# A change to a kernel

A Trainium2 kernel in raw Bass. Each change is traced through the code before it is run; then its result is given, and at the end why.

## The inputs

The reference program's inputs, by name, type and shape:

~~~text
L0_attn_x: float32 [1, 2048, 128]
L0_attn_W_dq: float32 [128, 32]
L0_attn_W_uq: float32 [32, 128]
L0_attn_W_dkv: float32 [128, 32]
L0_attn_W_uk: float32 [32, 128]
L0_attn_W_uv: float32 [32, 128]
L0_attn_W_o: float32 [128, 128]
L0_ffn_weight: float32 [128, 128]
L0_ffn_bias: float32 [128]
L0_ffn_delta_w: float32 [128, 4]
L0_ffn_delta_act: float32 [1]
L1_attn_w_qkv: float32 [128, 192]
L1_attn_w_o: float32 [128, 128]
L1_ffn_expert_sel: float32 [16, 128]
L1_ffn_keys: float32 [16, 128, 32]
L1_ffn_values: float32 [16, 32, 128]
L1_ffn_route_scale: float32 [1]
~~~

## The kernel

This version passes the check below. Parts that the changes do not touch are left out, as marked.

~~~python
from contextlib import ExitStack
import numpy as np
import concourse.bass as bass
from concourse import mybir
F32 = mybir.dt.float32
BF16 = mybir.dt.bfloat16
I32 = mybir.dt.int32
U32 = mybir.dt.uint32
ALU = mybir.AluOpType
ACT = mybir.ActivationFunctionType
AX = mybir.AxisListType
P = 128
D = 128
T = 2048
NT = T // P
CH = 4
NC = NT // CH
C = CH * P
H = 16
DK = D // H
QUAD = 4
NQ = H // QUAD
QKW = (H + NQ) * DK
E = 16
EH = 32
TOPK = 4
BLK = 32
NB = D // BLK
LORA = 32
SPLIT = 6 * DK
PAIR = 2 * SPLIT
MROWS = 3
SCALE = 1.0 / float(np.sqrt(DK))
MASKED = -1e30
LN_EPS = 1e-5
L2_EPS = 1e-10
TINY = 1e-30
ROUND = 1.5 * 2.0 ** 22
UNITS = sum(2 * j + 2 for j in range(NC))
EXPS = QUAD * UNITS
STEPS = [(slot, j) for slot in range(2) for j in range(NC)]
STAGED = 16 * 2 * QUAD
LEAD = 5
PREP0 = ["stats", "root_a", "quant", "quant_t", "quant_tc", "ffn", "add_ffn", "root", "norm", "norm_t", "norm_tc", "down", "down_c", "up",
         "split", "spill"]
ATT_OUT = ["att_t", "att_tc", "att_o", "add_att"]
FFN = ["root", "quant", "quant_t", "quant_tc", "ffn", "add_ffn"]
MOE = ["root", "norm", "norm_t", "norm_tc", "logits", "sigmoid", "gates", "experts", "add"]
PREP1 = ["root", "norm", "norm_t", "norm_tc", "qkv", "qkv_c", "square", "root_qk", "rope", "qk_t", "split", "spill"]
def staged(*parts):
    return [(tag, stage) for tag, stages in parts for stage in stages]
BETWEEN = staged(("out0", ATT_OUT), ("mid", FFN), ("moe0", MOE), ("prep1", PREP1))
AFTER = staged(("out1", ATT_OUT), ("moe1", MOE))
def skewed(stages):
    for slot in range(len(stages) + NC - 1):
        for c in range(NC):
            if 0 <= slot - c < len(stages):
                yield stages[slot - c], c
def unit_blocks(j, u):
    if u < 2 * j:
        return [(2 * u, 0, 0), (2 * u + 1, 0, C)]
    if u == 2 * j:
        return [(CH * j, 0, 0), (CH * j + 1, P, C)]
    return [(CH * j + 2, 2 * P, 0), (CH * j + 3, 3 * P, 2 * P)]
def unit_width(j, u):
    _, first, at = unit_blocks(j, u)[1]
    return at + C - first
def subunits(k):
    return [(u, h) for u in range(2 * STEPS[k][1] + 2) for h in range(QUAD)]
def at_step(k):
    return sum(len(subunits(a)) for a in range(k))
def ring_plan(i):
    last = at_step(len(STEPS))
    plan = [[] for _ in range(last + 2)]
    if i == 0:
        seq = []
        for k, (_, j) in enumerate(STEPS):
            for n in range(QUAD * CH * (j + 1)):
                if k >= 1 and n == 2:
                    seq.append(("rows", k - 1))
                seq.append(("max", k, n))
        seq.append(("rows", len(STEPS) - 1))
        at, done = 0, seq.index(("rows", 0)) + 1 + 5
        plan[0] = seq[:done]
        for k in range(1, len(STEPS)):
            until, target = at_step(k) - LEAD, seq.index(("rows", k)) + 1
            part = seq[done:target]
            for n in range(until - at):
                plan[at + n + 1] += part[len(part) * n // (until - at):len(part) * (n + 1) // (until - at)]
            at, done = until, target
    for k in range(len(STEPS)):
        plan[at_step(k + 1) + QUAD + 2 if k + 1 < len(STEPS) else last + 1].append(("out", k))
    return plan
PLAN = [ring_plan(i) for i in range(2)]
RING = [[entry for part in plan for entry in part] for plan in PLAN]
def ring_entries(i, n):
    first = sum(len(part) for part in PLAN[i][:n + 1])
    return range(first, first + len(PLAN[i][n + 1]))
def build(nc, x_in, w_dq, w_uq, w_dkv, w_uk, w_uv, w_o0, w_q4, b_q4, delta_w, delta_a, w_qkv, w_o1,
          sel_t, keys, values, route, rope, out):
    ctx = ExitStack()
    with ctx:
        def sb(name, shape, dt=F32):
            return ctx.enter_context(nc.sbuf_tensor(name, shape, dt))
        def sem(name):
            return ctx.enter_context(nc.semaphore(name))
        def sems(tag, names):
            return {n: sem(f"{tag}_{n}") for n in names}
        X = sb("X", [P, NT, D])
        Y = sb("Y", [P, NT, D])
        YT = sb("YT", [P, T])
# ... lines 112 to 125 left out
        ga = sb("ga", [P, 1])
        wqkv = sb("wqkv", [P, QKW + NQ * DK])
        selt = sb("selt", [P, E])
        keys_s = sb("keys_s", [P, E * EH])
# ... lines 130 to 133 left out
        ident = sb("ident", [P, P])
        identb = sb("identb", [P, P], BF16)
        tri = sb("tri", [P, 2, P])
        trib = sb("trib", [P, 2, P], BF16)
        amax = sb("amax", [P, NT])
        scale = sb("scale", [P, NT])
# ... lines 140 to 145 left out
        VN = sb("VN", [P, NT, D])
        qkv_s = sb("qkv_s", [P, NC, CH, QKW])
        ss = sb("ss", [P, NC, CH * (H + NQ)])
        QS = sb("QS", [P, 2, QUAD, T], BF16)
        KS = sb("KS", [P, 2, 2, T], BF16)
        VS = sb("VS", [P, 2, QUAD, NT, 32])
        PT = sb("PT", [P, 2, QUAD, 2 * C])
        OS = sb("OS", [P, 2, C])
        ON = sb("ON", [P, NT, D])
        rden = sb("rden", [P, 2, CH, QUAD])
        mxp = sb("mxp", [P, QUAD, CH, NC])
        negm = sb("negm", [P, QUAD, CH])
        mrest = sb("mrest", [P, QUAD, CH])
# ... lines 159 to 171 left out
        ST = [ctx.enter_context(nc.psum_tensor(f"ST{i}", [P, 2 * C], F32)) for i in range(2)]
        ST2 = ctx.enter_context(nc.psum_tensor("ST2", [P, 2 * C], F32))
        PS = [ctx.enter_context(nc.psum_tensor(f"PS{i}", [P, C], F32)) for i in range(2)]
        bank = [b[:, C * a:C * (a + 1)] for b in ST + [ST2] for a in range(2)] + [b[:, :] for b in PS]
        PO = PS[0]
        st_bufs = [ST, ST + [ST2]]
        ring_banks = [[bank[4], bank[5], bank[7]], [bank[7]]]
        scratch = nc.dram_tensor("split_scratch", [2, 6, P, T], BF16).ap()
        Q_SPILL = [(0, 3, 0, 0), (3, 2, 1, 0), (5, 1, 2, 0)]
        K_SPILL = [(0, 3, 0, 1), (3, 2, 0, 1), (5, 1, 0, 1)]
        s_x = [sem(f"x_loaded{c}") for c in range(NC)]
        s_w4 = sem("ffn_weight_loaded")
        s_w = sem("weights_loaded")
# ... lines 185 to 198 left out
        sem_of = {"out0": sems("out0", ATT_OUT), "out1": sems("out1", ATT_OUT), "mid": sems("mid", FFN + ["stats"]),
                  "moe0": sems("moe0", moe_names), "moe1": sems("moe1", moe_names), "prep1": p1}
        att = [sems(f"att{i}", ["staged0", "staged1", "v_staged", "st_ready", "exp_done", "pv_done", "po_ready", "po_copied",
                                "ring_ready", "ring_done", "mx_red", "mparts",
                                "m_staged0", "m_staged1", "rden"]) for i in range(2)]
        s_out = sem("output_stored")
        block = ctx.enter_context(nc.Block())
        def tiles(c):
            return slice(CH * c, CH * (c + 1))
        def chunk(c):
            return slice(C * c, C * (c + 1))
        def sums_copy(eng, copy, i, it, k):
            eng.wait_ge(att[i]["pv_done"], it * (2 * UNITS) + at_step(k + 1) // QUAD)
            if k >= 2:
                eng.wait_ge(att[i]["ring_ready"], it * len(RING[i]) + RING[i].index(("out", k - 2)) + 1)
            copy(OS[:, k % 2, :], PO[:, :]).then_inc(att[i]["po_copied"], 1)
        @block.sync
        def _(sp):
            xv = x_in.rearrange("b (t p) d -> p (b t) d", p=P)
            for dst, src in ((w4[:, :], w_q4), (dw[:, :], delta_w),
                             (da[:, :], delta_a.unsqueeze(0).broadcast_to([P, 1]))):
                sp.dma_start(dst, src).then_inc(s_w4, 16)
            for c in range(NC):
                sp.dma_start(X[:, tiles(c), :], xv[:, tiles(c), :]).then_inc(s_x[c], 16)
            for dst, src in (
                (bias[:, :], b_q4.unsqueeze(0)), (wdown[:, 0:LORA], w_dq), (wdown[:, LORA:2 * LORA], w_dkv),
                (wup[0:LORA, 0, :], w_uq), (wup[LORA:2 * LORA, 0, :], w_uk), (wup[LORA:2 * LORA, 1, :], w_uv),
# ... lines 226 to 229 left out
            ):
                sp.dma_start(dst, src).then_inc(s_w, 16)
            def spill(s, krows, c):
                sp.wait_ge(s["split"], c + 1)
                for a, n, rows in ((0, P, Q_SPILL), (1, krows, K_SPILL)):
                    for row, k, part, step in rows:
                        src = split[0:n, a, part:part + k, chunk(c)] if step else \
                            split[0:n, a, part, chunk(c)].unsqueeze(1).broadcast_to([n, k, C])
                        sp.dma_start(scratch[a, row:row + k, 0:n, chunk(c)].rearrange("s p t -> p s t"),
                                     src).then_inc(s["spill"], 16)
            def stage(i, g):
                slot = g % 2
                if g >= 2:
                    sp.wait_ge(att[i]["pv_done"], UNITS * (g - 1))
                for h in range(QUAD):
                    r0, pair = SPLIT * (h % 2), h // 2
                    q0 = (QUAD * g + h) * DK
                    k0 = q0 if i == 0 else g * DK
                    sp.dma_start(QS[r0:r0 + SPLIT, slot, h, :],
                                 scratch[0, :, q0:q0 + DK, :]).then_inc(att[i][f"staged{slot}"], 16)
                    sp.dma_start(KS[r0:r0 + SPLIT, slot, pair, :],
                                 scratch[1, :, k0:k0 + DK, :]).then_inc(att[i][f"staged{slot}"], 16)
            def stage_max(g, j):
                n = NC * g + j
                sp.wait_ge(att[0]["ring_done"], len(RING[0]) * (g // 2) + RING[0].index(("rows", n % len(STEPS))) + 1)
                for h in range(QUAD):
                    m = MROWS * CH
                    sp.dma_start(QS[PAIR:PAIR + MROWS, g % 2, h, chunk(j)],
                                 mrows[m * h:m * (h + 1), n % 2, :]).then_inc(att[0][f"m_staged{n % 2}"], 16)
            for c in range(NC):
                spill(a0, P, c)
            sp.wait_ge(a0["spill"], 16 * 6 * NC)
            sp.wait_ge(s_slots, 1)
            stage(0, 0)
            stage(0, 1)
            for g in range(NQ):
                for j in range(NC):
                    if g >= 1 and g + 1 < NQ and j == 1:
                        stage(0, g + 1)
                    stage_max(g, j)
            for c in range(NC):
                spill(p1, NQ * DK, c)
            sp.wait_ge(p1["spill"], 16 * 6 * NC)
            for g in range(NQ):
                stage(1, g)
            ov = out.rearrange("b (t p) d -> p (b t) d", p=P)
            for c in range(NC):
                sp.wait_ge(sem_of["moe1"]["add"], c + 1)
                sp.dma_start(ov[:, tiles(c), :], X[:, tiles(c), :]).then_inc(s_out, 16)
            sp.wait_ge(s_out, 16 * NC)
        @block.gpsimd
        def _(pool):
            nc.gpsimd.memset(ident[:, :], 0.0)
            nc.gpsimd.memset(tri[:, :, :], 0.0)
            nc.gpsimd.memset(ones[:, :], 1.0)
            nc.gpsimd.memset(mpad[:, :], 0.0)
            nc.gpsimd.iota(iota[:, :], pattern=[[1, E]], base=0, channel_multiplier=0,
                           allow_small_or_imprecise_dtypes=True).then_inc(s_setup, 1)
            pool.wait_ge(s_setup, 1)
            nc.gpsimd.affine_select(out=ident[:, :], in_=ident[:, :], compare_op=ALU.not_equal, fill=1.0,
                                    base=0, pattern=[[-1, P]], channel_multiplier=1).then_inc(s_masks, 1)
            nc.gpsimd.affine_select(out=tri[:, 0, :], in_=tri[:, 0, :], compare_op=ALU.is_ge, fill=MASKED,
                                    base=0, pattern=[[1, P]], channel_multiplier=-1).then_inc(s_masks, 1)
            nc.gpsimd.affine_select(out=tri[:, 1, :], in_=tri[:, 1, :], compare_op=ALU.is_ge, fill=MASKED,
                                    base=0, pattern=[[-1, P]], channel_multiplier=1).then_inc(s_masks, 1)
            nc.gpsimd.memset(VS[:, :, :, :, :], 1.0)
            nc.gpsimd.memset(QS[:, :, :, :], 0.0)
            nc.gpsimd.memset(KS[:, :, :, :], 1.0).then_inc(s_slots, 1)
            pool.wait_ge(s_slots, 1)
            def stage_v(i, g, slot):
                for h in range(QUAD):
                    v0 = g * (QUAD * DK) + h * DK if i == 0 else g * DK
                    nc.gpsimd.tensor_copy(VS[:, slot, h, :, 0:DK],
                                          VN[:, :, bass.ds(v0, DK)]).then_inc(att[i]["v_staged"], 1)
            for i, s in ((0, a0), (1, p1)):
                pool.wait_ge(s["v_c"] if i == 0 else s["qkv_c"], NC)
                for g in range(NQ):
                    if g >= 2:
                        pool.wait_ge(att[i]["pv_done"], UNITS * (g - 1))
                    stage_v(i, g, g % 2)
        @block.tensor
        def _(pe):
            mm = nc.tensor.matmul
            def transposes(src, b, s, before, name, c):
                pe.wait_ge(before, c + 1)
                if c >= 1:
                    pe.wait_ge(s[name + "c"], c)
                for t in range(CH):
                    last = nc.tensor.transpose(bank[b][:, P * t:P * (t + 1)], src(CH * c + t), ident[:, :])
                last.then_inc(s[name], 1)
            def quant_matmul(b, s, c):
                pe.wait_ge(s["quant_tc"], c + 1)
                if c == 0:
                    pe.wait_ge(s_w4t, 1)
                else:
                    pe.wait_ge(s["add_ffn"], c)
                for t in range(CH):
                    o = bank[b][:, P * t:P * (t + 1)]
                    n = CH * c + t
                    mm(o, YT[:, P * n:P * (n + 1)], w4t[:, :], start=True, stop=False)
                    last = mm(o, ones[:, :], bias[:, :], start=False, stop=True)
                last.then_inc(s["ffn"], 1)
            def att_out(i, stg, c):
# ... lines 333 to 335 left out
                if stg == "att_o":
# ... lines 337 to 339 left out
                    for t in range(CH):
                        n = CH * c + t
                        last = mm(bank[1][:, P * t:P * (t + 1)], YT[:, P * n:P * (n + 1)], wo[:, i, :],
                                  start=True, stop=True)
                    last.then_inc(s["att_o"], 1)
            def experts(s, stg, c):
                if stg == "norm_t":
                    transposes(lambda n: Y[:, n, :], 0, s, s["norm"], "norm_t", c)
                if stg == "logits":
                    pe.wait_ge(s["norm_tc"], c + 1)
                    if c >= 1:
                        pe.wait_ge(s["sigmoid"], c)
                    for t in range(CH):
                        n = CH * c + t
                        last = mm(bank[7][:, E * t:E * (t + 1)], YT[:, P * n:P * (n + 1)], selt[:, :],
                                  start=True, stop=True)
                    last.then_inc(s["logits"], 1)
                if stg == "experts":
                    def hidden(n):
                        if n >= 2:
                            pe.wait_ge(s["gated"], n - 1)
                        mm(bank[2 + n % 2], YT[:, P * n:P * (n + 1)], keys_s[:, :], start=True,
                           stop=True).then_inc(s["hidden"], 1)
                    def hidden_t(n):
                        pe.wait_ge(s["gated"], n + 1)
                        if n >= 2:
                            pe.wait_ge(s["hidden_tc"], n - 1)
                        for a in range(E * EH // P):
                            last = nc.tensor.transpose(bank[4 + n % 2][:, P * a:P * (a + 1)],
                                                       hid[:, n % 2, P * a:P * (a + 1)], ident[:, :])
                        last.then_inc(s["hidden_t"], 1)
                    def outs(n):
                        pe.wait_ge(s["hidden_tc"], n + 1)
                        for a in range(E * EH // P):
                            last = mm(bank[6][:, P * (n % CH):P * (n % CH + 1)], hidt[:, n % 2, P * a:P * (a + 1)],
                                      vals_s[:, a, :], start=(a == 0), stop=(a == E * EH // P - 1))
                        return last
                    if c >= 1:
                        pe.wait_ge(s["add"], c)
                    for t in range(CH + 2):
                        if t < CH:
                            hidden(CH * c + t)
                        if 1 <= t < CH + 1:
                            hidden_t(CH * c + t - 1)
                        if t >= 2:
                            last = outs(CH * c + t - 2)
                    last.then_inc(s["experts"], 1)
            def attention(i):
                s = att[i]
                rows = P if i == 0 else PAIR
                per = 2 * EXPS
                st = st_bufs[i]
                tile_cols = lambda t: slice(P * t, P * (t + 1))
                ring = len(RING[i])
                banks = ring_banks[i]
                def scores(it, k, u, h):
                    slot, j = STEPS[k]
                    n = at_step(k) + QUAD * u + h
                    if n >= len(st):
                        pe.wait_ge(s["exp_done"], it * per + (n - len(st) + 1))
                    if u == 0 and h == 0 and i == 0:
                        pe.wait_ge(s[f"m_staged{j % 2}"], it * (16 * QUAD * NC) + 16 * QUAD * (k // 2 + 1))
                    for kt, q0, at in unit_blocks(j, u):
                        diagonal = kt >= CH * j
                        w = C - q0
                        last = mm(st[n % len(st)][:, at:at + w], KS[0:rows, slot, h // 2, tile_cols(kt)],
                                  QS[0:rows, slot, h, C * j + q0:C * (j + 1)], start=True, stop=not diagonal)
                        if diagonal:
                            last = mm(st[n % len(st)][:, at:at + P], identb[:, :], trib[:, 0, :], start=False, stop=True)
                    last.then_inc(s["st_ready"], 1)
                def pv(it, k, u, a):
                    slot, j = STEPS[k]
                    v = at_step(k) // QUAD + u
                    if a == 0:
                        pe.wait_ge(s["exp_done"], it * per + QUAD * (v + 1))
                        if u == 0 and j == 0:
                            pe.wait_ge(s["v_staged"], it * (2 * QUAD) + QUAD * (slot + 1))
                        if u == 0 and k >= 1:
                            pe.wait_ge(s["po_copied"], it * len(STEPS) + k)
                    kt, q0, at = unit_blocks(j, u)[a]
                    w = C - q0
                    for h in range(QUAD):
                        last = mm(PO[32 * h:32 * (h + 1), q0:C], VS[:, slot, h, kt, :],
                                  PT[:, v % 2, h, at:at + w], start=(kt == 0), stop=(kt == CH * j + 3))
                    if a == 1:
                        last.then_inc(s["pv_done"], 1)
                def ring_entry(it, e):
                    kind, k = RING[i][e][0:2]
                    slot, j = STEPS[k]
                    to = banks[e % len(banks)]
                    if e >= len(banks):
                        pe.wait_ge(s["ring_done"], it * ring + (e - len(banks) + 1))
                    if kind == "out":
                        pe.wait_ge(s["po_copied"], it * len(STEPS) + k + 1)
                        for t in range(CH):
                            last = nc.tensor.transpose(to[:, tile_cols(t)], OS[:, k % 2, tile_cols(t)], ident[:, :])
                        last.then_inc(s["ring_ready"], 1)
                        return
                    if kind == "rows":
                        pe.wait_ge(s["mparts"], it * len(STEPS) + k + 1)
                        nc.tensor.transpose(to[:, 0:P // 2].bitcast(BF16), mpad[:, :],
                                            identb[:, :]).then_inc(s["ring_ready"], 1)
                        return
                    n = RING[i][e][2]
                    h, t, kc = n // (CH * (j + 1)), n // (j + 1) % CH, n % (j + 1)
                    if n == 0 and j == 0:
                        pe.wait_ge(s[f"staged{slot}"], it * STAGED + STAGED)
                    diagonal = kc == j
                    w = P * (t + 1) if diagonal else C
                    last = mm(to[:, 0:w], QS[0:PAIR, slot, h, tile_cols(CH * j + t)],
                              KS[0:PAIR, slot, h // 2, C * kc:C * kc + w], start=True, stop=not diagonal)
                    if diagonal:
                        last = mm(to[:, w - P:w], identb[:, :], trib[:, 1, :], start=False, stop=True)
                    last.then_inc(s["ring_ready"], 1)
                def body(it):
                    for e in ring_entries(i, -1):
                        ring_entry(it, e)
                    behind = None
                    for k, (slot, j) in enumerate(STEPS):
                        if i == 1 and j == 0:
                            pe.wait_ge(s[f"staged{slot}"], it * STAGED + STAGED)
                        for u, h in subunits(k):
                            scores(it, k, u, h)
                            if h % 2 == 1 and behind:
                                pv(it, *behind, h // 2)
                            for e in ring_entries(i, at_step(k) + QUAD * u + h):
                                ring_entry(it, e)
                            if h == QUAD - 1:
                                behind = (k, u)
                    for a in range(2):
                        pv(it, *behind, a)
                    for e in ring_entries(i, at_step(len(STEPS))):
                        ring_entry(it, e)
                    pe.wait_ge(s["ring_done"], it * ring + ring)
                with pe.Fori(0, NQ // 2) as it:
                    body(it)
            pe.wait_ge(s_w4q, 1)
            pe.wait_ge(s_masks, 3)
            nc.tensor.transpose(bank[7][:, 0:P], w4[:, :], ident[:, :]).then_inc(s_w4p, 1)
            pe.wait_ge(s_w, 16 * 14)
            pe.wait_ge(s_const, 2)
            for stg, c in skewed(PREP0):
                if stg == "quant_t":
                    transposes(lambda n: Y[:, n, :], 0, a0, a0["quant"], "quant_t", c)
                if stg == "ffn":
                    quant_matmul(1, a0, c)
                if stg == "norm_t":
                    transposes(lambda n: Y[:, n, :], 2, a0, a0["norm"], "norm_t", c)
                if stg == "down":
                    pe.wait_ge(a0["norm_tc"], c + 1)
                    if c >= 1:
                        pe.wait_ge(a0["down_c"], c)
                    mm(bank[3][0:2 * LORA, :], wdown[:, :], YT[:, chunk(c)], start=True,
                       stop=True).then_inc(a0["down"], 1)
                if stg == "up":
                    pe.wait_ge(a0["down_c"], c + 1)
                    if c >= 1:
                        pe.wait_ge(a0["split"], c)
                        pe.wait_ge(a0["v_c"], c)
                    mm(bank[4], wup[0:LORA, 0, :], ct[0:LORA, chunk(c)], start=True, stop=True)
                    mm(bank[5], wup[LORA:2 * LORA, 0, :], ct[LORA:2 * LORA, chunk(c)], start=True, stop=True)
                    for t in range(CH):
                        n = CH * c + t
                        last = mm(bank[6][:, P * t:P * (t + 1)], ct[LORA:2 * LORA, P * n:P * (n + 1)],
                                  wup[LORA:2 * LORA, 1, :], start=True, stop=True)
                    last.then_inc(a0["up"], 1)
            attention(0)
            for (part, stg), c in skewed(BETWEEN):
                if part == "out0":
                    att_out(0, stg, c)
                if part == "mid":
                    s = sem_of["mid"]
                    if stg == "quant_t":
                        if c == 0:
                            pe.wait_ge(sem_of["out0"]["att_tc"], NC)
                        transposes(lambda n: Y[:, n, :], 0, s, s["quant"], "quant_t", c)
                    if stg == "ffn":
                        if c == 0:
                            pe.wait_ge(sem_of["out0"]["add_att"], NC)
                        quant_matmul(1, s, c)
                if part == "moe0":
                    if stg == "norm_t" and c == 0:
                        pe.wait_ge(sem_of["mid"]["quant_tc"], NC)
                    experts(sem_of["moe0"], stg, c)
                if part == "prep1":
                    if stg == "norm_t":
                        if c == 0:
                            pe.wait_ge(sem_of["moe0"]["norm_tc"], NC)
                        transposes(lambda n: Y[:, n, :], 0, p1, p1["norm"], "norm_t", c)
                    if stg == "qkv":
                        pe.wait_ge(p1["norm_tc"], c + 1)
                        if c >= 1:
                            pe.wait_ge(p1["qkv_c"], c)
                        else:
                            pe.wait_ge(sem_of["moe0"]["gated"], NT)
                        w = QKW + NQ * DK
# ... lines 536 to 552 left out
            for (part, stg), c in skewed(AFTER):
                if part == "out1":
                    att_out(1, stg, c)
                else:
                    if stg == "norm_t" and c == 0:
                        pe.wait_ge(sem_of["out1"]["att_tc"], NC)
                    experts(sem_of["moe1"], stg, c)
        @block.scalar
        def _(act):
            def copy(dst, src):
                return nc.scalar.activation(dst, src, ACT.Copy)
            def root(s, c, before="stats", name="root"):
                act.wait_ge(s[before], c + 1)
                nc.scalar.activation(sd[:, tiles(c)], sd[:, tiles(c)], ACT.Sqrt).then_inc(s[name], 1)
            def copy_t(b, s, before, name, c):
                act.wait_ge(s[before], c + 1)
                copy(YT[:, chunk(c)], bank[b]).then_inc(s[name], 1)
            def first_parts(s, before, krows, c):
                act.wait_ge(s[before], c + 1)
                copy(split[:, 0, 0, chunk(c)], bank[4])
                copy(split[0:krows, 1, 0, chunk(c)], bank[5][0:krows, :]).then_inc(s["q1"], 1)
# ... lines 574 to 587 left out
            def attention(i):
                s = att[i]
                per = 2 * EXPS
                st = st_bufs[i]
                def body(it):
                    for k, (slot, j) in enumerate(STEPS):
                        for u, h in subunits(k):
                            n = at_step(k) + QUAD * u + h
                            v = n // QUAD
                            act.wait_ge(s["st_ready"], it * per + (n + 1))
                            if h == 0 and v >= 2:
                                act.wait_ge(s["pv_done"], it * (2 * UNITS) + (v - 1))
                            w = unit_width(j, u)
                            nc.scalar.activation(PT[:, v % 2, h, 0:w], st[n % len(st)][:, 0:w],
                                                 ACT.Exp, scale=SCALE).then_inc(s["exp_done"], 1)
                            if i == 0 and k >= 1 and (u, h) == (0, QUAD - 1):
                                sums_copy(act, copy, i, it, k - 1)
                    if i == 0:
                        sums_copy(act, copy, i, it, len(STEPS) - 1)
                    else:
                        act.wait_ge(s["pv_done"], it * (2 * UNITS) + 2 * UNITS)
                with act.Fori(0, NQ // 2) as it:
                    body(it)
# ... lines 611 to 669 left out
        def _(dve):
            chain = [0]
            def link(ins):
                chain[0] += 1
                ins.then_inc(s_dve, 1)
                dve.wait_ge(s_dve, chain[0])
            def stats(s, c, name="stats"):
                for n in range(CH * c, CH * (c + 1)):
                    last = nc.vector.bn_stats(stat[:, n, :], X[:, n, :])
                link(last)
                for n in range(CH * c, CH * (c + 1)):
                    last = nc.vector.bn_aggr(mv[:, n, :], stat[:, n, :])
                link(last)
                nc.vector.tensor_scalar(sd[:, tiles(c)], mv[:, tiles(c), 1], LN_EPS, None, ALU.add).then_inc(s[name], 1)
            def norm(s, c, before="root"):
                dve.wait_ge(s[before], c + 1)
                link(nc.vector.reciprocal(rstd[:, tiles(c)], sd[:, tiles(c)]))
                for n in range(CH * c, CH * (c + 1)):
                    last = nc.vector.tensor_scalar(Y[:, n, :], X[:, n, :], mv[:, n, 0:1], rstd[:, n:n + 1],
                                                   ALU.subtract, ALU.mult)
                return last
# ... lines 691 to 708 left out
            def quant_norm(s, c, before="root"):
                link(norm(s, c, before))
                quantise(Y[:, tiles(c), :].rearrange("p t d -> p (t d)"), CH * NB,
                         ga[:, 0:1].broadcast_to([P, CH * NB])).then_inc(s["quant"], 1)
                dve.wait_ge(s["quant"], c + 1)
            def add(s, before, b, factor, c):
                dve.wait_ge(s[before], c + 1)
                x = X[:, tiles(c), :].rearrange("p t d -> p (t d)")
                return nc.vector.scalar_tensor_tensor(out=x, in0=bank[b], scalar=factor, in1=x,
                                                      op0=ALU.mult, op1=ALU.add)
            def other_parts(s, krows, c):
                dve.wait_ge(s["q1"], c + 1)
                for a, n in ((0, P), (1, krows)):
                    part = lambda k: split[0:n, a, k, chunk(c)]
                    r = rest[0:n, a, :]
                    link(nc.vector.tensor_tensor(r, bank[4 + a][0:n, :], part(0), ALU.subtract))
                    link(nc.vector.tensor_copy(part(1), r))
                    last = nc.vector.tensor_tensor(part(2), r, part(1), ALU.subtract)
                    if a == 0:
                        link(last)
                last.then_inc(s["split"], 1)
            def experts(s, stg, c):
                if stg == "norm":
                    norm(s, c).then_inc(s["norm"], 1)
                if stg == "gates":
                    dve.wait_ge(s["sigmoid"], c + 1)
                    for n in range(CH * c, CH * (c + 1)):
                        last = nc.vector.max(top[:, n, :], prob[:, n, :])
                    link(last)
                    for n in range(CH * c, CH * (c + 1)):
# ... lines 739 to 747 left out
                    link(nc.vector.tensor_reduce(gs, g, AX.X, ALU.add))
                    link(nc.vector.tensor_scalar(gs, gs, 1e-9, None, ALU.max))
                    link(nc.vector.reciprocal(gs, gs))
                    link(nc.vector.tensor_scalar(gs, gs, route_s[:, 0:1], None, ALU.mult))
# ... lines 752 to 754 left out
                if stg == "experts":
                    for t in range(CH):
                        n = CH * c + t
                        dve.wait_ge(s["hidden"], n + 1)
                        if n >= 2:
                            dve.wait_ge(s["hidden_t"], n - 1)
                        h = bank[2 + n % 2].rearrange("p (e h) -> p e h", e=E)
                        nc.vector.scalar_tensor_tensor(
                            out=hid[:, n % 2, :].rearrange("p (e h) -> p e h", e=E), in0=h, scalar=0.0,
                            in1=gate[:, n, :].unsqueeze(2).broadcast_to([P, E, EH]), op0=ALU.max,
                            op1=ALU.mult).then_inc(s["gated"], 1)
                if stg == "add":
                    add(s, "experts", 6, 0.5, c).then_inc(s["add"], 1)
                    dve.wait_ge(s["add"], c + 1)
            def attention(i):
                s = att[i]
                ring = len(RING[i])
                banks = ring_banks[i]
                def ring_entry(it, e):
                    kind, k = RING[i][e][0:2]
                    slot, j = STEPS[k]
                    src = banks[e % len(banks)]
                    if kind == "out":
                        if i == 1:
                            sums_copy(dve, nc.vector.tensor_copy, i, it, k)
                        dve.wait_ge(s["ring_ready"], it * ring + (e + 1))
                        out_norm(it, k, src)
                    elif kind == "rows":
                        if k >= 2:
                            dve.wait_ge(s[f"m_staged{k % 2}"], it * (16 * QUAD * NC) + 16 * QUAD * (k // 2))
                        dve.wait_ge(s["ring_ready"], it * ring + (e + 1))
                        nc.vector.tensor_copy(mrows[:, k % 2, :], src[:, 0:P // 2].bitcast(BF16)[
                            0:QUAD * MROWS * CH, :]).then_inc(s["ring_done"], 1)
                    else:
                        n = RING[i][e][2]
                        h, t, kc = n // (CH * (j + 1)), n // (j + 1) % CH, n % (j + 1)
                        w = P * (t + 1) if kc == j else C
                        dve.wait_ge(s["ring_ready"], it * ring + (e + 1))
                        nc.vector.tensor_reduce(mxp[:, h, t, kc:kc + 1], src[:, 0:w], AX.X,
                                                ALU.max).then_inc(s["ring_done"], 1)
                        if n == QUAD * CH * (j + 1) - 1:
                            dve.wait_ge(s["ring_done"], it * ring + (e + 1))
                            row_max(it, k, j)
                def row_max(it, k, j):
                    r = 4 * len(STEPS)
                    nc.vector.tensor_reduce(negm[:, :, :], mxp[:, :, :, 0:j + 1], AX.X, ALU.max,
                                            negate=True).then_inc(s["mx_red"], 1)
                    dve.wait_ge(s["mx_red"], it * r + (4 * k + 1))
                    nc.vector.tensor_copy(mparts[:, :, 0, :], negm[:, :, :]).then_inc(s["mx_red"], 1)
                    dve.wait_ge(s["mx_red"], it * r + (4 * k + 2))
                    nc.vector.tensor_tensor(mrest[:, :, :], negm[:, :, :], mparts[:, :, 0, :],
                                            ALU.subtract).then_inc(s["mx_red"], 1)
                    dve.wait_ge(s["mx_red"], it * r + (4 * k + 3))
                    nc.vector.tensor_copy(mparts[:, :, 1, :], mrest[:, :, :]).then_inc(s["mx_red"], 1)
                    dve.wait_ge(s["mx_red"], it * r + (4 * k + 4))
                    nc.vector.tensor_tensor(mparts[:, :, 2, :], mrest[:, :, :], mparts[:, :, 1, :],
                                            ALU.subtract).then_inc(s["mparts"], 1)
                def out_norm(it, k, src):
                    slot, j = STEPS[k]
                    o = src.rearrange("p (t h w) -> p t h w", t=CH, h=QUAD)
                    nc.vector.reciprocal(rden[:, k % 2, :, :], o[:, :, :, DK]).then_inc(s["rden"], 1)
                    dve.wait_ge(s["rden"], it * len(STEPS) + (k + 1))
                    dst = ON[:, tiles(j), bass.ds(it * (2 * QUAD * DK) + slot * (QUAD * DK), QUAD * DK)].rearrange(
                        "p t (h d) -> p t h d", h=QUAD)
                    nc.vector.tensor_tensor(dst, o[:, :, :, 0:DK],
                                            rden[:, k % 2, :, :].unsqueeze(3).broadcast_to([P, CH, QUAD, DK]),
                                            ALU.mult).then_inc(s["ring_done"], 1)
                def body(it):
                    for n in range(-1, at_step(len(STEPS)) + 1):
                        for e in ring_entries(i, n):
                            ring_entry(it, e)
                with dve.Fori(0, NQ // 2) as it:
                    body(it)
            dve.wait_ge(s_masks, 3)
            nc.vector.tensor_copy(identb[:, :], ident[:, :]).then_inc(s_const, 1)
            nc.vector.tensor_copy(trib[:, :, :], tri[:, :, :]).then_inc(s_const, 1)
            dve.wait_ge(s_w4, 16 * 3)
            dve.wait_ge(s_g, 1)
            quantise(w4[:, :], NB, gw[:, :]).then_inc(s_w4q, 1)
            dve.wait_ge(s_w4q, 1)
            for stg, c in skewed(PREP0):
# ... lines 836 to 849 left out
            attention(0)
            for (part, stg), c in skewed(BETWEEN):
                if stg == "add_att":
                    s = sem_of["out0"]
# ... lines 854 to 858 left out
                if stg == "add_ffn":
# ... lines 860 to 862 left out
                    stats(sem_of["moe0"], c)
                if part == "moe0":
                    experts(sem_of["moe0"], stg, c)
                    if stg == "add":
                        stats(p1, c)
                if part == "prep1" and stg == "norm":
                    norm(p1, c).then_inc(p1["norm"], 1)
                if stg == "square":
# ... lines 871 to 877 left out
                if stg == "rope":
                    heads = H + NQ
                    dve.wait_ge(p1["root_qk"], c + 1)
                    link(nc.vector.tensor_scalar(ss[:, c, :], ss[:, c, :], L2_EPS, None, ALU.add))
# ... lines 882 to 907 left out
_OUT = (1, T, D)
def rope_table():
    half = DK // 2
    inv = (np.float32(1.0) / np.float32(10000.0) ** (np.arange(half, dtype=np.float32) / np.float32(half))).astype(np.float32)
    ang = np.arange(T, dtype=np.float32)[:, None] * inv[None, :]
    cos, sin = np.cos(ang.astype(np.float64)), np.sin(ang.astype(np.float64))
    return np.stack([np.concatenate([cos, cos], 1), np.concatenate([-sin, sin], 1)], 1).astype(np.float32)
def kernel(L0_attn_x, L0_attn_W_dq, L0_attn_W_uq, L0_attn_W_dkv, L0_attn_W_uk, L0_attn_W_uv, L0_attn_W_o,
# ... lines 916 to 930 left out
    args = [nc.dram_tensor(k, v.shape, mybir.dt.from_np(v.dtype), kind="ExternalInput").ap()
            for k, v in arrays.items()]
    args.append(nc.dram_tensor("out_x", _OUT, F32, kind="ExternalOutput").ap())
# ... lines 934 to 937 left out
~~~

## The check

Each version is built for the chip and then run in the instruction-level simulator with its race detector on. The run must end, and the outputs must be finite and agree with the reference within bounds. A version can fail by a data race, a semaphore race, a deadlock, NaN or inf, wrong values, a read of memory that it has not written, or a refusal by the build. The simulator fills memory that was never written with NaN and refuses most reads of bytes that still belong to an earlier tile.

## Change 1, to the kernel above

~~~diff
--- before.py
+++ after.py
@@ -40,7 +40,8 @@
 EXPS = QUAD * UNITS
 STEPS = [(slot, j) for slot in range(2) for j in range(NC)]
 STAGED = 16 * 2 * QUAD
-LEAD = 5
+LEAD = 6
+AHEAD = 5
 PREP0 = ["stats", "root_a", "quant", "quant_t", "quant_tc", "ffn", "add_ffn", "root", "norm", "norm_t", "norm_tc", "down", "down_c", "up",
          "split", "spill"]
 ATT_OUT = ["att_t", "att_tc", "att_o", "add_att"]
@@ -74,25 +75,35 @@
     plan = [[] for _ in range(last + 2)]
     if i == 0:
         seq = []
-        for k, (_, j) in enumerate(STEPS):
-            for n in range(QUAD * CH * (j + 1)):
+        for k in range(len(STEPS) + 2):
+            for n in range(QUAD * CH * (STEPS[k % len(STEPS)][1] + 1)):
                 if k >= 1 and n == 2:
                     seq.append(("rows", k - 1))
                 seq.append(("max", k, n))
-        seq.append(("rows", len(STEPS) - 1))
-        at, done = 0, seq.index(("rows", 0)) + 1 + 5
-        plan[0] = seq[:done]
-        for k in range(1, len(STEPS)):
-            until, target = at_step(k) - LEAD, seq.index(("rows", k)) + 1
-            part = seq[done:target]
+        lead = seq.index(("rows", 0)) + 1 + AHEAD
+        period = seq.index(("rows", len(STEPS))) - seq.index(("rows", 0))
+        plan[0] = seq[:lead]
+        due = {at_step(k) - LEAD: seq.index(("rows", k)) + 1 for k in range(1, len(STEPS) + 1)}
+        due[last] = lead + period
+        at, done = 0, lead
+        while due:
+            until = max(due, key=lambda n: (due[n] - done) / (n - at))
+            part = seq[done:due[until]]
             for n in range(until - at):
                 plan[at + n + 1] += part[len(part) * n // (until - at):len(part) * (n + 1) // (until - at)]
-            at, done = until, target
+            at, done = until, due[until]
+            due = {n: target for n, target in due.items() if n > until}
     for k in range(len(STEPS)):
         plan[at_step(k + 1) + QUAD + 2 if k + 1 < len(STEPS) else last + 1].append(("out", k))
     return plan
 PLAN = [ring_plan(i) for i in range(2)]
 RING = [[entry for part in plan for entry in part] for plan in PLAN]
+RING_LOOP = [len(RING[i]) - len(PLAN[i][0]) for i in range(2)]
+def ring_count(i, entry, it=0):
+    return it * RING_LOOP[i] + RING[i].index(entry) + 1
+def rows_count(n):
+    it = max(n - 1, 0) // len(STEPS)
+    return ring_count(0, ("rows", n - it * len(STEPS)), it)
 def ring_entries(i, n):
     first = sum(len(part) for part in PLAN[i][:n + 1])
     return range(first, first + len(PLAN[i][n + 1]))
@@ -210,7 +221,7 @@
         def sums_copy(eng, copy, i, it, k):
             eng.wait_ge(att[i]["pv_done"], it * (2 * UNITS) + at_step(k + 1) // QUAD)
             if k >= 2:
-                eng.wait_ge(att[i]["ring_ready"], it * len(RING[i]) + RING[i].index(("out", k - 2)) + 1)
+                eng.wait_ge(att[i]["ring_ready"], ring_count(i, ("out", k - 2), it))
             copy(OS[:, k % 2, :], PO[:, :]).then_inc(att[i]["po_copied"], 1)
         @block.sync
         def _(sp):
@@ -243,7 +254,7 @@
                     sp.wait_ge(att[i]["pv_done"], UNITS * (g - 1))
                 for h in range(QUAD):
                     r0, pair = SPLIT * (h % 2), h // 2
-                    q0 = (QUAD * g + h) * DK
+                    q0 = (QUAD * (g % NQ) + h) * DK
                     k0 = q0 if i == 0 else g * DK
                     sp.dma_start(QS[r0:r0 + SPLIT, slot, h, :],
                                  scratch[0, :, q0:q0 + DK, :]).then_inc(att[i][f"staged{slot}"], 16)
@@ -251,7 +262,7 @@
                                  scratch[1, :, k0:k0 + DK, :]).then_inc(att[i][f"staged{slot}"], 16)
             def stage_max(g, j):
                 n = NC * g + j
-                sp.wait_ge(att[0]["ring_done"], len(RING[0]) * (g // 2) + RING[0].index(("rows", n % len(STEPS))) + 1)
+                sp.wait_ge(att[0]["ring_done"], rows_count(n))
                 for h in range(QUAD):
                     m = MROWS * CH
                     sp.dma_start(QS[PAIR:PAIR + MROWS, g % 2, h, chunk(j)],
@@ -264,9 +275,10 @@
             stage(0, 1)
             for g in range(NQ):
                 for j in range(NC):
-                    if g >= 1 and g + 1 < NQ and j == 1:
+                    if g >= 1 and j == 2:
                         stage(0, g + 1)
                     stage_max(g, j)
+            stage_max(NQ, 0)
             for c in range(NC):
                 spill(p1, NQ * DK, c)
             sp.wait_ge(p1["spill"], 16 * 6 * NC)
@@ -390,23 +402,24 @@
                 per = 2 * EXPS
                 st = st_bufs[i]
                 tile_cols = lambda t: slice(P * t, P * (t + 1))
-                ring = len(RING[i])
+                ring = RING_LOOP[i]
                 banks = ring_banks[i]
-                def scores(it, k, u, h):
+                def scores(it, k, u, h, a):
                     slot, j = STEPS[k]
                     n = at_step(k) + QUAD * u + h
-                    if n >= len(st):
+                    if n >= len(st) and a == 0:
                         pe.wait_ge(s["exp_done"], it * per + (n - len(st) + 1))
-                    if u == 0 and h == 0 and i == 0:
+                    if (u, h, a) == (0, 0, 0) and i == 0:
                         pe.wait_ge(s[f"m_staged{j % 2}"], it * (16 * QUAD * NC) + 16 * QUAD * (k // 2 + 1))
-                    for kt, q0, at in unit_blocks(j, u):
-                        diagonal = kt >= CH * j
-                        w = C - q0
-                        last = mm(st[n % len(st)][:, at:at + w], KS[0:rows, slot, h // 2, tile_cols(kt)],
-                                  QS[0:rows, slot, h, C * j + q0:C * (j + 1)], start=True, stop=not diagonal)
-                        if diagonal:
-                            last = mm(st[n % len(st)][:, at:at + P], identb[:, :], trib[:, 0, :], start=False, stop=True)
-                    last.then_inc(s["st_ready"], 1)
+                    kt, q0, at = unit_blocks(j, u)[a]
+                    diagonal = kt >= CH * j
+                    w = C - q0
+                    last = mm(st[n % len(st)][:, at:at + w], KS[0:rows, slot, h // 2, tile_cols(kt)],
+                              QS[0:rows, slot, h, C * j + q0:C * (j + 1)], start=True, stop=not diagonal)
+                    if diagonal:
+                        last = mm(st[n % len(st)][:, at:at + P], identb[:, :], trib[:, 0, :], start=False, stop=True)
+                    if a == 1:
+                        last.then_inc(s["st_ready"], 1)
                 def pv(it, k, u, a):
                     slot, j = STEPS[k]
                     v = at_step(k) // QUAD + u
@@ -425,7 +438,7 @@
                         last.then_inc(s["pv_done"], 1)
                 def ring_entry(it, e):
                     kind, k = RING[i][e][0:2]
-                    slot, j = STEPS[k]
+                    slot, j = STEPS[k % len(STEPS)]
                     to = banks[e % len(banks)]
                     if e >= len(banks):
                         pe.wait_ge(s["ring_done"], it * ring + (e - len(banks) + 1))
@@ -443,7 +456,7 @@
                     n = RING[i][e][2]
                     h, t, kc = n // (CH * (j + 1)), n // (j + 1) % CH, n % (j + 1)
                     if n == 0 and j == 0:
-                        pe.wait_ge(s[f"staged{slot}"], it * STAGED + STAGED)
+                        pe.wait_ge(s[f"staged{slot}"], it * STAGED + STAGED * (k // len(STEPS) + 1))
                     diagonal = kc == j
                     w = P * (t + 1) if diagonal else C
                     last = mm(to[:, 0:w], QS[0:PAIR, slot, h, tile_cols(CH * j + t)],
@@ -452,17 +465,25 @@
                         last = mm(to[:, w - P:w], identb[:, :], trib[:, 1, :], start=False, stop=True)
                     last.then_inc(s["ring_ready"], 1)
                 def body(it):
-                    for e in ring_entries(i, -1):
-                        ring_entry(it, e)
                     behind = None
                     for k, (slot, j) in enumerate(STEPS):
                         if i == 1 and j == 0:
                             pe.wait_ge(s[f"staged{slot}"], it * STAGED + STAGED)
                         for u, h in subunits(k):
-                            scores(it, k, u, h)
+                            entries = ring_entries(i, at_step(k) + QUAD * u + h)
+                            first = len(entries) // 3 if h % 2 else len(entries) // 2
+                            second = len(entries) - len(entries) // 3 if h % 2 else len(entries)
+                            if h % 2 and len(entries) == 2:
+                                first, second = 0, 1
+                            scores(it, k, u, h, 0)
+                            for e in entries[:first]:
+                                ring_entry(it, e)
+                            scores(it, k, u, h, 1)
+                            for e in entries[first:second]:
+                                ring_entry(it, e)
                             if h % 2 == 1 and behind:
                                 pv(it, *behind, h // 2)
-                            for e in ring_entries(i, at_step(k) + QUAD * u + h):
+                            for e in entries[second:]:
                                 ring_entry(it, e)
                             if h == QUAD - 1:
                                 behind = (k, u)
@@ -470,9 +491,13 @@
                         pv(it, *behind, a)
                     for e in ring_entries(i, at_step(len(STEPS))):
                         ring_entry(it, e)
-                    pe.wait_ge(s["ring_done"], it * ring + ring)
+                    if i == 1:
+                        pe.wait_ge(s["ring_done"], it * ring + ring)
+                for e in ring_entries(i, -1):
+                    ring_entry(0, e)
                 with pe.Fori(0, NQ // 2) as it:
                     body(it)
+                pe.wait_ge(s["ring_done"], len(RING[i]) + ring * (NQ // 2 - 1))
             pe.wait_ge(s_w4q, 1)
             pe.wait_ge(s_masks, 3)
             nc.tensor.transpose(bank[7][:, 0:P], w4[:, :], ident[:, :]).then_inc(s_w4p, 1)
@@ -768,11 +793,11 @@
                     dve.wait_ge(s["add"], c + 1)
             def attention(i):
                 s = att[i]
-                ring = len(RING[i])
+                ring = RING_LOOP[i]
                 banks = ring_banks[i]
                 def ring_entry(it, e):
                     kind, k = RING[i][e][0:2]
-                    slot, j = STEPS[k]
+                    slot, j = STEPS[k % len(STEPS)]
                     src = banks[e % len(banks)]
                     if kind == "out":
                         if i == 1:
@@ -819,8 +844,10 @@
                     nc.vector.tensor_tensor(dst, o[:, :, :, 0:DK],
                                             rden[:, k % 2, :, :].unsqueeze(3).broadcast_to([P, CH, QUAD, DK]),
                                             ALU.mult).then_inc(s["ring_done"], 1)
+                for e in ring_entries(i, -1):
+                    ring_entry(0, e)
                 def body(it):
-                    for n in range(-1, at_step(len(STEPS)) + 1):
+                    for n in range(at_step(len(STEPS)) + 1):
                         for e in ring_entries(i, n):
                             ring_entry(it, e)
                 with dve.Fori(0, NQ // 2) as it:
~~~

### Trace

1. The diff, hunk by hunk.
 - Constants: `LEAD` goes 5 to 6, `AHEAD = 5` is new.
 - `ring_plan`: for i = 0, `seq` runs over ten steps. It is spread over the subunits by steepest due slope. `RING_LOOP`, `ring_count` and `rows_count` are new.
 - `sums_copy`: the `ring_ready` wait uses `ring_count`.
 - sync: `stage` takes `g % NQ` for `q0`, `stage_max` waits on `rows_count(n)`, `stage(0, g + 1)` moves to j == 2 and also runs at g = 3, and `stage_max(NQ, 0)` is added.
 - tensor: `scores` is split into halves a = 0, 1. The ring stride becomes `RING_LOOP`, and the `staged` wait gains `k // len(STEPS) + 1`. Entries are interleaved, the prologue moves ahead of `Fori`, and the closing `ring_done` wait moves.
 - vector: the same stride, `k % len(STEPS)`, and prologue before the loop.

2. Sizes. `at_step` is 0, 8, 24, 48, 80, 88, 104, 128, 160. In `seq` the "rows" entries stand at 18, 51, 100, 165, 182, 215, 264, 329, 346. So `lead` = 24 and `period` = 328, which is 320 max entries plus 8 rows. The highest target is 352 and `seq` has 377 entries, so no slice runs short. With eight "out" entries, `RING_LOOP[0]` = 336 and `len(RING[0])` = 360. For i = 1 they are 8 and 8.

3. The slope loop. From (0, 24), subunit 2 wins at 14. From (2, 52), 18 wins at 3.06. From (18, 101), 42 wins at 2.7. From (42, 166), 122 wins at 2.05. From (122, 330), 160 wins at 0.58 over 154 at 0.53. Every due point is met: rows 5 lands near subunit 66, rows 6 near 90, rows 7 near 121, rows 8 near 151. The highest plan slot is 161, inside `last + 2` = 162.

4. Does the periodic ring line up over the trips? The prologue covers `max(1, 2..6)` last, and trip 0 ends with `max(9, 2..6)`, the same place one period later. Trip 1 begins at e = 24, physical entry 360. 24 % 3 and 360 % 3 are both 0, so bank order (4, 5, 7) holds. PE waits `ring_done >= 336 + 22` = 358, the entry that last used that bank. The final wait is 360 + 336 = 696, and the total is 24 + 2 * 336 = 696. For i = 1 it is 8 + 8 = 16, also the total.

5. With the closing wait gone for i = 0, what does trip 1 lean on?
 - ST: scores n = 0, 1 have no `exp_done` wait, but the last pv of trip 0 waited for `exp_done` 160.
 - PO: pv at k = 0 has no `po_copied` wait, but the "out" 7 entry at subunit 160 made PE wait for `po_copied` 8.
 - OS: copies k = 0, 1 skip the `ring_ready` wait, but they wait for `pv_done` of trip 1, issued after out 6 and out 7. The Trainium skill (TensorE: Matmul & The Clock Gate) says matmuls start and finish in program order.
 - PT: `sums_copy` 7 waited for `pv_done` 40 on the scalar engine.
 - i = 1 keeps its closing wait; its e = 0 has no `ring_done` wait.

6. Counts with k = 8. `row_max` at k = 8 waits for `it * 32 + 33`. The prologue added 4 and k = 1..7 added 28, so the first increment of k = 8 is the 33rd (65th in trip 1). `mparts` waits for `it * 8 + 9` likewise. `mxp` is read only after `ring_done >= it * 336 + e + 1`.

7. `mrows` double buffer. For k = 8, DVE waits for `m_staged0` 256, the DMAs of n = 0, 2, 4, 6. For k = 2 of trip 1 it waits for 320, adding n = 8. For k = 1 of trip 1 the line `if k >= 2` gives no wait, though n = 9 overwrites what n = 7's DMA reads. Is that a race? Scores k = 7 of trip 0 waited on PE for `m_staged1` 256, and the rows transpose of trip 1 follows it in PE order. DVE copies only after that transpose's `ring_ready`. Ordered.

8. sync waits. `rows_count(8)` gives trip 0, rows 8. `rows_count(9)` gives trip 1, rows 1. `rows_count(16)` gives trip 1, rows 8. n = 0 gives 19, in the prologue. Each matches the entry that filled `mrows[:, n % 2, :]`.

9. Staging of slots. `stage(0, 2)` waits for `pv_done` 20, reached at subunit 83. All slot 0 score and max reads of g = 0 precede that on PE. `max(8, 0)`, at seq 327, falls near subunit 120 and waits for `staged0` 256. In trip 1 the wait is 384, met by g = 0, 2, 4, so the added `stage(0, 4)` is needed and present. `stage(0, 3)` needs `pv_done` 40 (end of trip 0). Its reader `max(4, 0)` of trip 1 is near subunit 40 and waits for `staged1` 256.

10. A cycle through sync? It handles n = 4, 5, then `stage(0, 2)`, then n = 6. PE needs n = 6 at subunit 104 and `pv_done` 20 comes at 83. DVE's rows 7 needs only n = 5. For g = 2, n = 8 and 9 are handled first and `pv_done` 40 precedes trip 1. PE needs n = 10 at subunit 24, after rows 2 by 18. For g = 3, `pv_done` 60 comes at subunit 83 of trip 1, before n = 14 is wanted at 104. No cycle.

11. The surplus work at the end. `stage(0, 4)` reads scratch rows of g = 0, in bounds through `g % NQ`. PE waits for it before leaving attention, so `spill(p1)` and `stage(1, 0)` come later through the `split` chain. `stage_max(4, 0)` has no waiter. It writes `QS[96:99, 0, h, 0:512]`. Layer 1 stages partitions 0 to 95 and reads `0:PAIR`, also 96, so nothing touches those bytes, and i = 1 has no rows entry to rewrite `mrows`. Its old reader, scores of g = 2, ended long before rows 8 of trip 1. The allocation of `mrows` is left out.

12. Split scores. The halves keep their order, `exp_done` is waited for at a = 0 and `st_ready` rises at a = 1. In units u = 2j + 1 both halves share a bank, but the first group has stopped before the second's start. The Trainium skill (PSUM page) says a first matmul clears bits, not data, so the first half's result stands. Entries in between write banks 4, 5, 7, not ST banks 0 to 3 or PO's bank 6.

13. Entry partition. [:first], [first:second] and [second:] cover each range once, in order. For i = 1 an "out" entry alone has second = 1 and runs before the pv. It needs `po_copied` k + 1, hence `pv_done` from subunit +3, already issued. That pv waits for the same count, so nothing is blocked.

14. Nothing found. The riskiest accesses are DVE's rewrite of `mrows` at k = 1 in trip 1, closed by the PE wait on `m_staged{j % 2}` at k = 7, and the unwaited last `stage_max`, whose bytes have no later user in the printed lines. The forecast is a pass, with a small doubt for that unwaited DMA and the omitted lines.

Verdict before the run: it passes the check (chance of passing: 88 in 100).

### Result

The version failed with a semaphore race.

~~~text
SemaphoreRace: The program ends on core 0 but no engine of the core is ordered after these semaphore increments. Wait for each on core 0 before the program ends (a plain Pool drain also waits for Pool's own DMAs):
  semaphore $205 att0_m_staged0: SP (I-227) (incremented it to 528), SP (I-228) (incremented it to 544), SP (I-229) (incremented it to 560), SP (I-230) (incremented it to 576)
~~~

## Trying a fix

Step 11 found it: `stage_max(4, 0)` has no waiter. `m_staged0` gets 64 per even n; n = 14 reaches 512, the last count awaited. `stage_max(NQ, 0)`, n = 16, makes the four unordered increments, 528 to 576. No fifth group's scores exist, so dropping the transfers beats awaiting them.

~~~diff
--- before.py
+++ after.py
@@ -279,5 +279,4 @@
                         stage(0, g + 1)
                     stage_max(g, j)
-            stage_max(NQ, 0)
             for c in range(NC):
                 spill(p1, NQ * DK, c)
~~~

Without n = 16 the semaphore ends at 512, which PE awaits at k = 6 and DVE at k = 8 of the second trip. `stage(0, 4)` stays, because `max(8, 0)` needs its 384. The later spills still wait for `split`. No wait asks for 576 in the printed lines. The message names only these increments and the run reached its end, so a hidden second fault is the main doubt. Chance of passing: 92 in 100.

The patched version passed the check.

The run confirms that the program passes without the four surplus transfers; it was not run on a chip. The patch cures the fault: the increments are gone, and every remaining one on that semaphore is counted by a wait. It gives up only the staging of n = 16, which no scores read. Keeping that call and adding an SP wait for 576 after it was another place to mend.

## Why change 1 failed

The deciding rule comes from the message: by the time the program ends, some engine of the core must be ordered after every semaphore increment that a DMA makes, whether or not the data of the DMA is read. In the original kernel n stopped at 15, and PE's waits in `scores` covered all the increments of both `m_staged` semaphores.

On a chip the printed code shows no harm (not run). The DMAs write `QS[96:99, 0, h, 0:512]`, layer 1 uses partitions 0 to 95, `mrows` is not rewritten, and all of layer 1 follows. The objection is the checker's.

The trace in hindsight. Step 11 saw the unwaited DMA and then asked only whether anyone touches the bytes. It assumed that a DMA whose data nobody uses needs no wait, and never asked who is ordered after its increments when the program ends. Step 14 repeated this as "a small doubt for that unwaited DMA".

The printed code held a warning: the kernel closes even its output stores with `sp.wait_ge(s_out, 16 * NC)`. Step 7 had already worked out two of DVE's waits on this semaphore, 256 for k = 8 of trip 0 and 320 for k = 2 of trip 1, but did not carry them to the last one and compare it with the final total.

Step 11 is right that `stage(0, 4)` is waited for by PE, and the patched version rightly keeps that call.

To carry over. When a software pipeline runs one surplus stage past the last trip, compare each semaphore's final total with the largest value anyone waits for. Where the total is larger, look for something else that orders an engine after the remaining increments. Under this checker, a DMA whose data is never read still needs its completion ordered before the program ends.
